# A change to a kernel

A Trainium2 kernel in raw Bass. Each change is traced through the code before it is run; then its result is given, and at the end why.

## The inputs

From the reference program:

~~~python
kernel_name = 'mk_gnn_preln_d1_gnn_r8_25a263'
_drawn_inputs = setup_inputs
def setup_inputs(seed: int=0):
    np.random.seed(seed)
    _w = jnp.asarray
    def _rec_inputs():
        import jax
        import jax.numpy as jnp
        _gk = jax.random.key(seed)
        x = -0.0001006 + 1 * jax.random.normal(jax.random.fold_in(_gk, 1), (6250, 96), jnp.float32)
        _s = jax.random.randint(jax.random.fold_in(_gk, 2), (100000,), 0, 6250, jnp.int32)
        _d = jax.random.randint(jax.random.fold_in(_gk, 3), (100000,), 0, 6250, jnp.int32)
        _loop = jnp.arange(6250, dtype=jnp.int32)
        src = jnp.concatenate([_s, _d, _loop])
        dst = jnp.concatenate([_d, _s, _loop])
        _o = jnp.argsort(dst, stable=True)
        src = src[_o]
        dst = dst[_o]
        edge_attr_96 = -4.21973e-05 + 0.999841 * jax.random.normal(jax.random.fold_in(_gk, 12), (206250, 96), jnp.float32)
        return (x, src, dst, edge_attr_96)
    x, src, dst, edge_attr_96 = _rec_inputs()
    def _L0_gnn_setup():
        import jax, jax.numpy as jnp
        import numpy as np
        N_NODES = 6250
        N_EDGES = 100000
        EMB = 96
        HID = 2 * EMB
        key = jax.random.key(seed)
        ks = jax.random.split(key, 8)
        h = jax.random.normal(ks[0], (N_NODES, EMB), dtype=jnp.float32)
        edge_attr = jax.random.normal(ks[1], (N_EDGES, EMB), dtype=jnp.float32)
        src = jax.random.randint(ks[2], (N_EDGES,), 0, N_NODES, dtype=jnp.int32)
        dst = jax.random.randint(ks[3], (N_EDGES,), 0, N_NODES, dtype=jnp.int32)
        W1 = jax.random.normal(ks[4], (EMB, HID), dtype=jnp.float32) * (1.0 / np.sqrt(EMB))
        b1 = jnp.zeros((HID,), dtype=jnp.float32)
        W2 = jax.random.normal(ks[5], (HID, EMB), dtype=jnp.float32) * (1.0 / np.sqrt(HID))
        b2 = jnp.zeros((EMB,), dtype=jnp.float32)
        eps = jnp.zeros((1,), dtype=jnp.float32)
        return {'h': h, 'edge_attr': edge_attr, 'src': src, 'dst': dst, 'W1': W1, 'b1': b1, 'W2': W2, 'b2': b2, 'eps': eps}
    _L0_gnn_all = _L0_gnn_setup()
    _L0_gnn_in = {k: v for k, v in _L0_gnn_all.items() if k in ('W1', 'b1', 'W2', 'b2', 'eps')}
    del _L0_gnn_all
    return {'x': x, 'src': src, 'dst': dst, 'edge_attr_96': edge_attr_96, 'L0_gnn_W1': _L0_gnn_in['W1'], 'L0_gnn_b1': _L0_gnn_in['b1'], 'L0_gnn_W2': _L0_gnn_in['W2'], 'L0_gnn_b2': _L0_gnn_in['b2'], 'L0_gnn_eps': _L0_gnn_in['eps']}
def setup_inputs(seed=0):
    import zlib
    import numpy as np
    out = dict(_drawn_inputs(seed))
    spreads = {'L0_gnn_b1': (0.0, 0.8), 'L0_gnn_b2': (0.0, 0.8)}
    factors = {}
    for name, (base, spread) in spreads.items():
        noise = np.random.default_rng([zlib.crc32(name.encode()), seed]).standard_normal(out[name].shape)
        drawn = base * np.exp(spread * noise) if base else spread * noise
        out[name] = jnp.asarray(drawn.astype(out[name].dtype))
    for name, factor in factors.items():
        out[name] = (out[name] * factor).astype(out[name].dtype)
    return out
~~~

## The kernel

This version passes the check below. Parts that the changes do not touch are left out, as marked.

~~~python
from contextlib import ExitStack
import concourse.bass as bass
from concourse import mybir
F32 = mybir.dt.float32
I32 = mybir.dt.int32
F16 = mybir.dt.float16
ALU = mybir.AluOpType
ACT = mybir.ActivationFunctionType
AX_X = mybir.AxisListType.X
P = 128
STEP = 32
TILE_NODES = 2
TPB = P // TILE_NODES
CHUNK = 16
CHUNKS = TPB // CHUNK
OCT = 8
OCTS = TPB // OCT
GROUP = 32
GROUPS = P // GROUP
GT = 10
TURN = 3
OBS = 4
WINS = 3
WINDOW = P // STEP
SPREAD = 64
SCALE = 4096.0
EDGES_AFTER = 2
RELU_AFTER = 4
SLOTS_AFTER = (10, 2, 0, 6, 10, 8, 4, 9)
SLOTS_FIRST = 0
GATHERED = 5
ATTACHED = (12, 20, 26, 32, 40)
TAIL_CUTS = (8, 18, 34)
FETCH_ROWS = 12
SOURCES_AT = (12, 20, 26)
STORE_LAG = 7
KEYS_AFTER = 24
DEVIATION_AT = (15, 24)
SCALAR_H = 46
RES_FIRST = 40
RES_ROWS = 8
def build(nc, x, src, dst, edge, w1, b1, w2, b2, eps, out):
    N, C = x.shape
    E = src.shape[0]
    H = w1.shape[1] // C
    NT = -(-N // P)
    NM = NT - GATHERED
    NLAST = N - (NT - 1) * P
    ZW = NT * TILE_NODES
    UNDER_H = NT - GROUPS * GT
    SAMPLES = -(-E // STEP)
    PAIRS = -(-NT // 2)
    MPAIRS = -(-NM // 2)
    GE = P * GT
    ELAST = E - GE
    GCOLS = PAIRS * 2 * GROUPS
    assert 0 < UNDER_H < GROUPS * GT and RES_FIRST == GROUPS * GT
    SLOT_CUTS = [sum(SLOTS_AFTER[:o]) for o in range(OCTS + 1)]
    assert SLOT_CUTS[OCTS] == NT
    assert ZW % 2 == 0 and NT <= SPREAD and len(ATTACHED) == GATHERED and not any(a % 2 for a in ATTACHED) and ATTACHED[-1] <= NM - 3
    DP = 126
    DW = 1632
    DK = DW // STEP
    DREST = E - DP * DW
    assert 0 < DREST < DW and DW % STEP == 0 and P * DK >= SAMPLES + WINDOW
    LASTROW = SAMPLES
    MAXR = -(-SAMPLES // 4) + 1
    HALF = 24
    FAR = 32767
    OUT_AT = P
    GATHERED_OUT_AT = 2 * P
    TURN_AT = 2 * P
    with ExitStack() as ctx:
        def sb(name, shape, dt=F32):
            return ctx.enter_context(nc.sbuf_tensor(name, shape, dt))
        def pb(name, shape, dt=F32):
            return ctx.enter_context(nc.psum_tensor(name, shape, dt))
        def sem(name):
            return ctx.enter_context(nc.semaphore(name))
        keys_dram = nc.dram_tensor("packed_keys", [P * DK, STEP * 2], I32).ap()
        h_dram = nc.dram_tensor("h_rows", [NT * P, 2 * C], F16).ap()
        x_sb = sb("x_sb", [P, NT, C])
        hl = sb("hl", [P, NT, 2 * C], F16)
        adj_home = sb("adj", [P, 2, NT, P], F16)
        adj = [adj_home[:, k, :, :] for k in range(2)]
        edge_home = sb("edges", [P, TURN, GROUPS, GT, C])
        edges = [edge_home[:, k, :, :, :] for k in range(TURN)]
        dst_sb = [sb(f"dst{k}", [P, GROUPS, GT], I32) for k in range(TURN)]
        gather_home = sb("gathered_edges", [P, 2, GROUPS, GT, C])
        gathered = [gather_home[:, k, :, :, :] for k in range(2)]
        gather_rows = [gathered[k].rearrange("p g t c -> p (g t c)").bitcast(F16).rearrange("p (g t c) -> p g t c", g=GROUPS, t=GT) for k in range(2)]
        assert GATHERED * GROUPS * GT <= 5 * DK
        sources_home = sb("sources", [P, 5 * DK], I32)
        gather_src = sources_home[:, 0:GATHERED * GROUPS * GT].rearrange("p (j g t) -> p j g t", j=GATHERED, g=GROUPS)
        gather_hot = sb("gather_hot", [P, GROUPS * GT, GROUP])
        hot_words = gather_hot[:, :, :].rearrange("p t w -> p (t w)")
        taken = [0]
        def early_words(count):
            taken[0] += count
            assert taken[0] <= GROUPS * GT * GROUP
            return hot_words[:, taken[0] - count:taken[0]]
        gather_hot16 = sb("gather_hot16", [P, GROUPS * GT, GROUP], F16)
        gather_rel16 = sb("gather_rel16", [P, GROUPS, GT, 2], F16)
        z_home = sb("z", [P, CHUNKS, CHUNK, ZW], F16)
        lo_home = sb("lo_hot", [P, CHUNKS, CHUNK, P], F16)
        z = [z_home[:, k, :, :] for k in range(CHUNKS)]
        lo_hot = [lo_home[:, k, :, :] for k in range(CHUNKS)]
        hot = [sb(f"hot{k}", [P, GROUPS * GT, GROUP]) for k in range(2)]
        hot16 = sb("hot16", [P, GROUPS * GT, GROUP], F16)
        rel16 = sb("rel16", [P, GROUPS, GT, 2], F16)
        rel = sb("rel", [P, GROUPS, GT])
# ... lines 112 to 119 left out
        D = scratch[0][:, 0:DW + 1]
        S = scratch[1][:, 0:DW]
# ... lines 122 to 126 left out
        CONSTS_AT = 6 * NT + 2 * GCOLS
# ... lines 128 to 134 left out
        SH = PAIRS + 1
# ... lines 136 to 180 left out
        hid = sb("hid", [C + 1, H, P])
        ob = [sb(f"ob{k}", [P, C]) for k in range(OBS)]
        gather_agg = sb("gather_agg", [P, C])
        gather_aggT = sb("gather_aggT", [C, P])
        gather_hid = sb("gather_hid", [C + 1, H, P])
        gather_ob = sb("gather_ob", [P, C])
        zeros = sb("zeros", [P, P], F16)
        spare = sb("spare", [P, 1])
# ... lines 189 to 253 left out
        out_done = sem("out_done")
        out_ready = sem("out_ready")
        out_stored = [sem(f"out_stored{k}") for k in range(OBS)]
        first_rel = sem("first_rel")
        first_hot = sem("first_hot")
# ... lines 259 to 268 left out
        gather_out_done = sem("gather_out_done")
        gather_out_ready = sem("gather_out_ready")
        gather_stored = sem("gather_stored")
        g_start = sem("g_start")
        g_row = sem("g_row_chain")
# ... lines 274 to 282 left out
        g_z = sem("g_z_ready")
        g_oct_done = sem("g_oct_done")
        g_oct_read = sem("g_oct_read")
        g_slots_done = sem("g_slots_done")
        g_sums = sem("g_sums_ready")
        g_aggT_done = sem("g_aggT_done")
        g_aggT = sem("g_aggT_ready")
        g_hid_done = sem("g_hid_done")
        g_hid = sem("g_hid_ready")
        g_out_done = sem("g_out_done")
        g_out_ready = sem("g_out_ready")
        g_stored = sem("g_out_stored")
        ROWS = [slice(0, HALF), slice(HALF, NT)]
        THIRDS = [slice(0, 16), slice(16, 32), slice(32, NT)]
        RES = [(RES_FIRST, NT)] + [(t, t + RES_ROWS) for t in range(0, RES_FIRST, RES_ROWS)]
        def all_stored(engine):
            for k in range(OBS):
                engine.wait_ge(out_stored[k], 16 * len(range(k, NM, OBS)))
            engine.wait_ge(gather_stored, 16 * GATHERED)
        def edges_after(b):
            return EDGES_AFTER if b else 1
        def attached(b):
            return ATTACHED.index(b) if b in ATTACHED else None
        RUNS = []
        for b in range(NM):
            RUNS.append(b)
            if b in ATTACHED:
                RUNS.append(NM + ATTACHED.index(b))
        def run_of(b):
            return RUNS.index(b)
        def runs_until(b):
            return RUNS.index(b) + 1
        def gathered_buffer(j):
            return (j + 1) % 2
        def edge_rows(b):
            return edges[run_of(b) % TURN]
        block = ctx.enter_context(nc.Block())
        @block.sync
        def _(sp):
            sp.wait_ge(d_clear, 1)
            sp.dma_start(D[0:DP, :], bass.AP(dst.tensor, 0, [[DW, DP], [1, DW + 1]])).then_inc(d_in, 16)
            sp.dma_start(D[DP:DP + 1, 0:DREST], dst[DP * DW:E].rearrange("(o k) -> o k", o=1)).then_inc(d_in, 16)
            sp.wait_ge(s_clear, 1)
            sp.dma_start(S[0:DP, :], src[0:DP * DW].rearrange("(p k) -> p k", k=DW)).then_inc(s_in, 16)
            sp.dma_start(S[DP:DP + 1, 0:DREST], src[DP * DW:E].rearrange("(o k) -> o k", o=1)).then_inc(s_in, 16)
            sp.dma_start(x_sb[:, 0:HALF, :], x[0:HALF * P, :].rearrange("(t p) c -> p t c", p=P)).then_inc(x_in[0], 16)
            sp.dma_start(x_sb[:, HALF:NT - 1, :], x[HALF * P:(NT - 1) * P, :].rearrange("(t p) c -> p t c", p=P)).then_inc(x_in[1], 16)
            sp.wait_ge(x_clear, 1)
            sp.dma_start(x_sb[0:NLAST, NT - 1, :], x[(NT - 1) * P:N, :]).then_inc(x_in[1], 16)
            sp.wait_ge(words_ready, 1)
            sp.wait_ge(lows_ready, 1)
            sp.dma_start(keys_dram.rearrange("(p k) e -> p (k e)", p=P), packed.rearrange("p e two -> p (e two)")).then_inc(keys_stored, 16)
            with nc.allow_non_contiguous_dma(reason="bias of 192 values to columns"):
                sp.dma_start(b1_sb[:, :], b1.rearrange("(j c) -> c j", c=C)).then_inc(w_in, 16)
            sp.dma_start(w1_sb[:, :, :], w1.rearrange("k (j c) -> k j c", c=C)).then_inc(w_in, 16)
            sp.dma_start(w2_sb[0:C, :, :], w2.rearrange("(j k) c -> k j c", k=C)).then_inc(w_in, 16)
            sp.dma_start(w2_sb[C:C + 1, 0, :], b2.rearrange("(o c) -> o c", o=1)).then_inc(w_in, 16)
            sp.dma_start(eps_sb[:, :], eps.partition_broadcast(P)).then_inc(w_in, 16)
            def load(s):
                starts = []
                for g in range(GROUPS):
                    at = RUNS[s] * GROUPS + g
                    starts.append(sp.value_load(e_tab[0:1, at:at + 1], min_val=0, max_val=ELAST))
                    sp.dma_start(dst_sb[s % TURN][:, g, :], dst[bass.ds(starts[g], GE)].rearrange("(p t) -> p t", t=GT)).then_inc(ids_in[s % TURN], 16)
                for g in range(GROUPS):
                    sp.dma_start(edges[s % TURN][:, g, :, :], edge[bass.ds(starts[g], GE), :].rearrange("(p t) c -> p t c", t=GT)).then_inc(edges_in[s % TURN], 16)
            def load_sources(j):
                for g in range(GROUPS):
                    at = (NM + j) * GROUPS + g
                    e0 = sp.value_load(e_tab[0:1, at:at + 1], min_val=0, max_val=ELAST)
                    sp.dma_start(gather_src[:, j, g, :], src[bass.ds(e0, GE)].rearrange("(p t) -> p t", t=GT)).then_inc(gather_src_in[j], 16)
            def store_h(k):
                t0, t1 = ROWS[k].start, ROWS[k].stop
                sp.wait_ge(hl_ready, k + 1)
                sp.dma_start(h_dram[t0 * P:t1 * P, :].rearrange("(t p) c -> p t c", p=P), hl[:, t0:t1, :]).then_inc(h_stored, 16)
            def store(b):
                rows = min(P, N - b * P)
                sp.wait_ge(out_ready, b + 1)
                sp.dma_start(out[b * P:b * P + rows, :], ob[b % OBS][0:rows, :]).then_inc(out_stored[b % OBS], 16)
            def store_gathered(j):
                b = NM + j
                rows = min(P, N - b * P)
                sp.wait_ge(gather_out_ready, j + 1)
                sp.dma_start(out[b * P:b * P + rows, :], gather_ob[0:rows, :]).then_inc(gather_stored, 16)
            sp.wait_ge(tab_ready, 1)
            load(0)
            load(1)
            load(2)
            store_h(0)
            for s in range(TURN, NT):
                sp.wait_ge(edges_done, s - TURN + 1)
                load(s)
                if s == TURN:
                    load_sources(0)
                    store_h(1)
                if s == TURN + 1:
                    load_sources(1)
                if RUNS[s] >= NM:
                    continue
                b = RUNS[s]
                if b in SOURCES_AT:
                    load_sources(SOURCES_AT.index(b) + 2)
                if b >= STORE_LAG:
                    store(b - STORE_LAG)
                if attached(b - STORE_LAG) is not None:
                    store_gathered(attached(b - STORE_LAG))
            for b in range(NM - STORE_LAG, NM + 1):
                if attached(b) is not None and b >= NM - 1:
                    store_gathered(attached(b))
                if b == NM:
                    continue
                store(b)
                if attached(b) is not None and b < NM - 1:
                    store_gathered(attached(b))
            sp.wait_ge(need_ready, 1)
            passes = sp.value_load(need_i[0:1, 3:4], min_val=1, max_val=MAXR)
            all_stored(sp)
            at = sp.alloc_register("edge_row")
            total_passes = sp.alloc_register("sync_passes")
            sp.reg_mov(total_passes, 0)
            value = sp.alloc_register("sync_wait_value")
            def reached(signal, count):
                sp.reg_mov(value, count)
                sp.wait_ge(need_ready, 1)
                sp.wait_ge(signal, value)
            def general_block(b, rows):
                with sp.Fori(0, passes) as r:
                    n = sp.snap(total_passes, min_val=0, max_val=NT * MAXR)
                    reached(g_edges_done, n)
                    for g in range(GROUPS):
                        e0 = sp.value_load(e_gen[0:1, bass.ds(b * GROUPS + g, 1)], min_val=0, max_val=ELAST)
                        sp.reg_mov(at, e0 + r * GE)
                        sp.reg_alu(at, at, ELAST, ALU.min)
                        e1 = sp.snap(at, min_val=0, max_val=ELAST)
                        sp.dma_start(dst_sb[0][:, g, :], dst[bass.ds(e1, GE)].rearrange("(p t) -> p t", t=GT)).then_inc(g_ids_in, 16)
                        sp.dma_start(edges[0][:, g, :, :], edge[bass.ds(e1, GE), :].rearrange("(p t) c -> p t c", t=GT)).then_inc(g_edges_in, 16)
                    sp.reg_add(total_passes, total_passes, 1)
                reached(g_out_ready, b + 1)
                sp.dma_start(out[bass.ds(b * P, rows), :], ob[0][0:rows, :]).then_inc(g_stored, 16)
                reached(g_stored, (b + 1) * 16)
            with sp.If(passes > 1):
                with sp.Fori(0, NT - 1) as b:
                    general_block(b, P)
                general_block(NT - 1, NLAST)
        @block.gpsimd
        def _(pool):
            nc.gpsimd.iota(iota_i[:, :], [[1, P]], base=0, channel_multiplier=0).then_inc(iotas, 1)
            nc.gpsimd.iota(diff_i[:, :], [[1, P]], base=0, channel_multiplier=-1).then_inc(iotas, 1)
            nc.gpsimd.iota(z_marks_i[:, :], [[1, NT], [SPREAD, TILE_NODES]], base=0, channel_multiplier=0).then_inc(iotas, 1)
            nc.gpsimd.iota(base_i[:, :], [[SPREAD * TILE_NODES * P, PAIRS]], base=0, channel_multiplier=SPREAD * TILE_NODES).then_inc(iotas, 1)
            nc.gpsimd.iota(gbase_i[:, :], [[GROUP, GCOLS]], base=0, channel_multiplier=0).then_inc(iotas, 1)
            nc.gpsimd.iota(place_i[:, :], [[1, GT]], base=0, channel_multiplier=GT).then_inc(iotas, 1)
            nc.gpsimd.memset(ones[:, :], 1.0).then_inc(iotas, 1)
            pool.wait_ge(iotas, 7)
            nc.gpsimd.tensor_copy(gbase[:, :], gbase_i[:, :])
            nc.gpsimd.tensor_copy(place[:, :], place_i[:, :])
            nc.gpsimd.tensor_copy(base[:, :], base_i[:, :]).then_inc(bases_ready, 1)
            pool.wait_ge(bases_ready, 1)
            def window(index, to, done):
                nc.gpsimd.indirect_dma_start(out=to[:, :, :].rearrange("p e two -> p (e two)"), out_offset=None, in_=keys_dram,
                                             in_offset=bass.IndirectOffsetOnAxis(ap=index, axis=0)).then_inc(done, 16)
            def fetch(q):
                if q >= WINS:
                    pool.wait_ge(turned, q - WINS + 1)
                window(row_i[:, q:q + 1], win[q % WINS], win_in[q % WINS])
            pool.wait_ge(hist_done, 1)
            pool.wait_ge(words_ready, 1)
            nc.gpsimd.tensor_tensor(steps, D[0:DP + 1, 1:DW + 1], D[0:DP + 1, 0:DW], ALU.subtract).then_inc(steps_ready, 1)
            pool.wait_ge(row_ready, 1)
            pool.wait_ge(keys_stored, 16)
            for q in range(WINS):
                fetch(q)
            pool.wait_ge(w_in, 16 * 5)
            nc.gpsimd.tensor_scalar(eps_sb[:, :], eps_sb[:, :], 1.0, None, ALU.add).then_inc(eps_ready, 1)
            fetch(WINS)
            fetch(WINS + 1)
            pool.wait_ge(h_stored, 32)
            def gather_row(r):
                j, at = r // (GROUPS * GT), r % (GROUPS * GT)
                if j == 0:
                    if at == GROUPS * GT - UNDER_H:
                        pool.wait_ge(res_ready, 1)
                    at = (at + UNDER_H) % (GROUPS * GT)
                g, t = at // GT, at % GT
                k = gathered_buffer(j)
                if r % (GROUPS * GT) == 0:
                    pool.wait_ge(gather_src_in[j], 16 * GROUPS)
                    if j == 1:
                        pool.wait_ge(res_ready, len(RES))
# ... lines 472 to 477 left out
            for r in range(GATHERED * GROUPS * GT):
                if r and r % FETCH_ROWS == 0 and fetched < MPAIRS:
                    fetch(fetched)
                    fetched += 1
# ... lines 482 to 490 left out
            def reached(signal, count):
                pool.reg_mov(value, count)
                pool.wait_ge(need_ready, 1)
                pool.wait_ge(signal, value)
            ROW_OPS = 2
            def general_block(b):
# ... lines 497 to 499 left out
                with pool.Fori(0, passes) as r:
                    n = pool.snap(total_passes, min_val=0, max_val=NT * MAXR)
                    nc.gpsimd.memset(spare[:, :], 0.0).then_inc(g_row, 1)
                    reached(g_row, n * (ROW_OPS + 1) + 1)
                    nc.gpsimd.tensor_scalar(xrow[:, :], xrow[:, :], 4.0, float(LASTROW), ALU.add, ALU.min).then_inc(g_row, 1)
                    reached(g_row, n * (ROW_OPS + 1) + 2)
                    nc.gpsimd.tensor_copy(xrow_i[:, :], xrow[:, :]).then_inc(g_row, 1)
# ... lines 507 to 517 left out
        def _(v):
            link = [0]
            def chain(ins):
                link[0] += 1
                ins.then_inc(link_done, 1)
                v.wait_ge(link_done, link[0])
# ... lines 524 to 539 left out
            def one_hots(out, keys, marks, tiles, width):
                return nc.vector.tensor_tensor(
                    out.rearrange("p t (w two) -> p t w two", two=2),
                    marks[0:out.shape[0], 0:width].rearrange("p (o w two) -> p o w two", o=1, two=2).broadcast_to([out.shape[0], tiles, width // 2, 2]),
                    keys.rearrange("p t (o two) -> p t o two", o=1).broadcast_to([out.shape[0], tiles, width // 2, 2]), ALU.is_equal)
            def moments(t0, t1):
                for t in range(t0, t1):
                    last = nc.vector.bn_stats(bn[:, t, :], x_sb[:, t, :])
                return last
            def variance(k):
                sl = THIRDS[k]
                parts = [bn[:, sl, c:c + 1].rearrange("p t o -> p (t o)") for c in range(6)]
                both, apart, spread = (stat[:, c, sl] for c in range(3))
                nc.vector.tensor_tensor(both, parts[1], parts[4], ALU.add)
                nc.vector.tensor_tensor(spread, parts[2], parts[5], ALU.add)
                chain(nc.vector.tensor_tensor(apart, parts[1], parts[4], ALU.subtract))
                chain(nc.vector.tensor_tensor(apart, apart, apart, ALU.mult))
                chain(nc.vector.scalar_tensor_tensor(spread, apart, C / 4.0, spread, ALU.mult, ALU.add))
                nc.vector.tensor_scalar(spread, spread, 1.0 / C, 1e-5, ALU.mult, ALU.add).then_inc(var_ready, 1)
            def normal(k):
                v.wait_ge(std_ready, k + 1)
                chain(nc.vector.reciprocal(rstd[:, THIRDS[k]], rstd[:, THIRDS[k]]))
                nc.vector.scalar_tensor_tensor(shift[:, THIRDS[k]], stat[:, 0, THIRDS[k]], -0.5, rstd[:, THIRDS[k]],
                                               ALU.mult, ALU.mult).then_inc(norm_ready, 1)
            def rest_of_h():
                v.wait_ge(norm_ready, 3)
                for t in range(SCALAR_H, NT):
                    last = nc.vector.tensor_scalar(h_sb[:, t, :], x_sb[:, t, :], rstd[:, t:t + 1], shift[:, t:t + 1], ALU.mult, ALU.add)
                chain(last)
                nc.vector.tensor_scalar(h_sb[:, SCALAR_H:NT, :], h_sb[:, SCALAR_H:NT, :], 0.0, None, ALU.max).then_inc(h_rest, 1)
            def low_part(k):
                v.wait_ge(h_ready, k + 1)
                if k == 1:
                    v.wait_ge(h_rest, 1)
                v.wait_ge(high_ready, k + 1)
                nc.vector.scalar_tensor_tensor(hl[:, ROWS[k], C:2 * C], h_sb[:, ROWS[k], :], SCALE, hl[:, ROWS[k], 0:C],
                                               ALU.mult, ALU.subtract).then_inc(hl_ready, 1)
# ... lines 577 to 612 left out
            chain(nc.vector.tensor_scalar(e_raw[:, :], oct_ps[:, 0, 0:GCOLS], float(STEP), None, ALU.mult))
            nc.vector.tensor_scalar(e_tab[:, :], e_raw[:, :], float(ELAST), None, ALU.min).then_inc(tab_ready, 1)
            nc.vector.tensor_copy(reach_row[:, :], key_ps[0:1, 2 * P:3 * P]).then_inc(spread_read, 1)
            chain(moments(26, 32))
            variance(1)
            def pick(q):
                v.wait_ge(win_in[q % WINS], (q // WINS + 1) * 16)
                if q >= 2:
                    v.wait_ge(turned, q - 1)
                nc.vector.tensor_scalar(keyT[q % 2][:, :], win[q % WINS][:, :, 0], base[:, q:q + 1], 1.0 / SPREAD, ALU.subtract, ALU.mult).then_inc(keys_ready, 1)
# ... lines 623 to 628 left out
            def passes_needed():
                v.wait_ge(spread_read, 2)
                nc.vector.tensor_scalar(row[:, :], row[:, :], keep[:, 0:1], None, ALU.mult)
                chain(nc.vector.tensor_scalar(e_raw[:, :], e_raw[:, :], keep[:, 0:1], None, ALU.mult))
                nc.vector.tensor_scalar(e_gen[:, :], e_raw[:, :], float(ELAST), None, ALU.min)
                chain(nc.vector.tensor_tensor(span[:, 0:GCOLS - 1], ends[:, 1:GCOLS], span[:, 0:GCOLS - 1], ALU.subtract))
                nc.vector.tensor_reduce(need[:, 1:2], span[:, 0:GCOLS - 1], AX_X, ALU.max)
# ... lines 636 to 644 left out
                chain(nc.vector.tensor_tensor(need[:, 0:1], need[:, 0:1], need[:, 1:2], ALU.max))
                nc.vector.tensor_scalar(need_i[:, 3:4], need[:, 0:1], float(MAXR), None, ALU.min).then_inc(need_ready, 1)
            def residual(piece):
                rows = slice(*RES[piece])
                if piece == 0:
                    v.wait_ge(eps_ready, 1)
                    v.wait_ge(hl_ready, 2)
                nc.vector.scalar_tensor_tensor(x_sb[:, rows, :], h_sb[:, rows, :], eps_sb[:, 0:1], x_sb[:, rows, :],
                                               ALU.mult, ALU.add).then_inc(res_ready, 1)
            def keep_sorted():
                v.wait_ge(falls_done, 1)
                nc.vector.tensor_scalar(keep[:, :], mlp_ps[:, 2 * PAIRS:2 * PAIRS + 1], 0.0, None, ALU.is_equal).then_inc(keep_ready, 1)
            def relative(ids, at, done, value):
                nc.vector.tensor_tensor(rel[:, :, :], ids[:, :, :],
                                        gbase[:, at].rearrange("p (g o) -> p g o", o=1).broadcast_to([P, GROUPS, GT]),
                                        ALU.subtract).then_inc(done, 1)
                v.wait_ge(done, value)
            def compare():
                return nc.vector.tensor_tensor(
                    hot[0][:, :, :],
                    iota_w[:, :].rearrange("p (o w) -> p o w", o=1).broadcast_to([P, GROUPS * GT, GROUP]),
                    rel[:, :, :].rearrange("p g (t o) -> p (g t) o", o=1).broadcast_to([P, GROUPS * GT, GROUP]), ALU.is_equal)
            def first_hots():
                v.wait_ge(ids_in[0], 16 * GROUPS)
                relative(dst_sb[0], slice(0, GROUPS), first_rel, 1)
                compare().then_inc(first_hot, 1)
            def edge_hots(b):
                s = run_of(b)
                v.wait_ge(ids_in[s % TURN], (s // TURN + 1) * (16 * GROUPS))
                if b >= 2:
                    v.wait_ge(hot_ready, b - 1)
                nc.vector.tensor_tensor(rel16[:, :, :, :],
                                        dst_sb[s % TURN][:, :, :].rearrange("p g (t o) -> p g t o", o=1).broadcast_to([P, GROUPS, GT, 2]),
                                        gbase[:, b * GROUPS:(b + 1) * GROUPS].rearrange("p (g o q) -> p g o q", o=1, q=1).broadcast_to([P, GROUPS, GT, 2]),
                                        ALU.subtract).then_inc(rel_ready, 1)
                v.wait_ge(rel_ready, b)
                one_hots(hot16[:, :, :], rel16[:, :, :, :].rearrange("p g t two -> p (g t) two"), iota_z, GROUPS * GT, GROUP).then_inc(narrow_ready, 1)
            def chunk(b, c):
                at = TPB * (b % 2) + CHUNK * c
                if b >= 1:
                    v.wait_ge(oct_done, b * OCTS + (2 * c + 2 - OCTS))
                one_hots(z[c], key2[b // 2 % 2][:, 0, at:at + CHUNK, :], z_marks, CHUNK, ZW)
                one_hots(lo_hot[c], key2[b // 2 % 2][:, 1, at:at + CHUNK, :], iota_z, CHUNK, P).then_inc(z_ready, 1)
            def finish(b):
                v.wait_ge(out_done, b + 1)
                if b < RES_FIRST:
                    v.wait_ge(res_ready, 2 + b // RES_ROWS)
                if b >= OBS:
                    v.wait_ge(out_stored[b % OBS], 16 * (b // OBS))
                nc.vector.tensor_tensor(ob[b % OBS][:, :], x_sb[:, b, :], mlp_ps[:, OUT_AT:OUT_AT + C], ALU.add).then_inc(out_ready, 1)
            def gathered_hots(j):
                s = run_of(NM + j)
                v.wait_ge(ids_in[s % TURN], (s // TURN + 1) * (16 * GROUPS))
                if j >= 1:
                    v.wait_ge(edges_done, runs_until(NM + j - 1))
                nc.vector.tensor_tensor(gather_rel16[:, :, :, :],
                                        dst_sb[s % TURN][:, :, :].rearrange("p g (t o) -> p g t o", o=1).broadcast_to([P, GROUPS, GT, 2]),
                                        gbase[:, (NM + j) * GROUPS:(NM + j + 1) * GROUPS].rearrange("p (g o q) -> p g o q", o=1, q=1).broadcast_to([P, GROUPS, GT, 2]),
                                        ALU.subtract).then_inc(gather_rel, 1)
                v.wait_ge(gather_rel, j + 1)
                one_hots(gather_hot16[:, :, :], gather_rel16[:, :, :, :].rearrange("p g t two -> p (g t) two"), iota_z, GROUPS * GT, GROUP).then_inc(gather_narrow, 1)
            def join_gathered(j):
                v.wait_ge(edges_done, runs_until(NM + j))
                if j >= 1:
                    v.wait_ge(gather_aggT_done, j)
                nc.vector.tensor_reduce(gather_agg[:, :], agg_ps[ATTACHED[j] % 2][:, 2 * C:4 * C].rearrange("p (two c) -> p c two", two=2), AX_X, ALU.add).then_inc(gather_agg_read, 1)
            def join(k):
                return nc.vector.tensor_reduce(agg[:, :], agg_ps[k][:, 0:2 * C].rearrange("p (two c) -> p c two", two=2), AX_X, ALU.add)
            def next_join(n):
                v.wait_ge(agg_done, n + 1)
                if n >= 1:
                    v.wait_ge(aggT_done, n)
                join(n % 2).then_inc(sums_ready, 1)
            def finish_gathered(j):
                v.wait_ge(gather_out_done, j + 1)
                if j >= 1:
                    v.wait_ge(gather_stored, 16 * j)
                nc.vector.tensor_tensor(gather_ob[:, :], x_sb[:, NM + j, :], mlp_ps[:, GATHERED_OUT_AT:GATHERED_OUT_AT + C], ALU.add).then_inc(gather_out_ready, 1)
            for b in range(NM):
                if b == 1:
# ... lines 725 to 728 left out
                chunk(b, 0)
                if attached(b - 1) is not None:
                    join_gathered(attached(b - 1))
                if b == 0:
                    normal(2)
                    rest_of_h()
                    first_hots()
                if b == 2:
                    keep_sorted()
                if b % 2 == 0 and b // 2 + 1 < MPAIRS:
                    pick(b // 2 + 1)
                chunk(b, 1)
                if 1 <= b < NM - 1 and attached(b) is None:
                    edge_hots(b + 1)
                if attached(b) is not None:
                    gathered_hots(attached(b))
                if b >= 4:
                    finish(b - 4)
                if attached(b - 3) is not None:
                    finish_gathered(attached(b - 3))
                if b >= 2:
                    next_join(b - 2)
                if b == 1:
                    low_part(1)
                for c in range(2, CHUNKS):
                    chunk(b, c)
                    if (b == 0 or attached(b) is not None) and c == CHUNKS - 1:
                        edge_hots(b + 1)
                if 2 <= b < 2 + len(RES):
                    residual(b - 2)
            passes_needed()
            finish(NM - 4)
            if attached(NM - 3) is not None:
                finish_gathered(attached(NM - 3))
            next_join(NM - 2)
            finish(NM - 3)
# ... lines 765 to 772 left out
            def reached(signal, count):
                v.reg_mov(value, count)
                v.wait_ge(need_ready, 1)
                v.wait_ge(signal, value)
            REL_OPS = 4
            def general_block(b):
# ... lines 779 to 806 left out
                reached(g_out_done, b + 1)
                nc.vector.tensor_tensor(ob[0][:, :], x_sb[:, bass.ds(b, 1), :].rearrange("p o c -> p (o c)"),
                                        mlp_ps[:, OUT_AT:OUT_AT + C], ALU.add).then_inc(g_out_ready, 1)
            with v.If(passes > 1):
                all_stored(v)
                with v.Fori(0, NT) as b:
                    general_block(b)
        @block.scalar
        def _(act):
            def copy_keys(out, first, tiles):
                return nc.scalar.activation(
                    out[:, :, 0:tiles, :],
                    key_ps[:, 0:2 * P].rearrange("p (a t o) -> p a t o", a=2, o=1)[:, :, first:first + tiles, :].broadcast_to([P, 2, tiles, 2]),
                    ACT.Copy)
            def next_keys(q):
                act.wait_ge(turned, q + 1)
                if q >= 2:
                    act.wait_ge(z_ready, (2 * q - 2) * CHUNKS)
                copy_keys(key2[q % 2], 0, 2 * TPB).then_inc(key_read, 1)
            def read_octet(k, o):
                return nc.scalar.activation(
                    adj[k][:, :, 2 * OCT * o:2 * OCT * (o + 1)].rearrange("p h (t q) -> p t h q", q=2),
                    oct_ps[:, o % 2, :].rearrange("p (t w) -> p t w", w=P)[:, :, 0:ZW].rearrange("p t (h q) -> p t h q", q=2),
                    ACT.Copy, scale=1.0 / SCALE)
            def take_turned(to, at, scale):
                return nc.scalar.activation(to[:, :], key_ps[0:C, at:at + P], ACT.Copy, scale=scale)
            def relu(to, at):
                for j in range(H):
                    last = nc.scalar.activation(to[0:C, j, :], key_ps[0:C, at + P * j:at + P * (j + 1)], ACT.Relu, bias=b1_sb[:, j:j + 1])
                return last
            act.wait_ge(split_ready, 1)
            nc.scalar.activation(packed_lo, S_lo.rearrange("p (e o) -> p e o", o=1).broadcast_to([P, DW, 2]), ACT.Copy).then_inc(lows_ready, 1)
            def deviation(k):
                act.wait_ge(var_ready, k + 1)
                nc.scalar.activation(rstd[:, THIRDS[k]], stat[:, 2, THIRDS[k]], ACT.Sqrt).then_inc(std_ready, 1)
            def high_part(k):
                act.wait_ge(h_ready, k + 1)
                if k == 1:
                    act.wait_ge(h_rest, 1)
                nc.scalar.activation(hl[:, ROWS[k], 0:C], h_sb[:, ROWS[k], :], ACT.Copy, scale=SCALE).then_inc(high_ready, 1)
            deviation(0)
            act.wait_ge(falls_clear, 1)
            act.wait_ge(steps_ready, 1)
            nc.scalar.activation(steps.bitcast(F32), steps, ACT.Relu, scale=-1.0, accum_out=falls[:, 0:1]).then_inc(falls_ready, 1)
            for t in range(SCALAR_H):
                if t in DEVIATION_AT:
                    deviation(DEVIATION_AT.index(t) + 1)
                for k in range(3):
                    if t == THIRDS[k].start:
                        act.wait_ge(norm_ready, k + 1)
                last = nc.scalar.activation(h_sb[:, t, :], x_sb[:, t, :], ACT.Relu, bias=shift[:, t:t + 1], scale=rstd[:, t:t + 1])
                if t + 1 == HALF:
                    last.then_inc(h_ready, 1)
                if t + 1 == KEYS_AFTER:
                    next_keys(0)
                if t + 1 == HALF:
                    high_part(0)
            last.then_inc(h_ready, 1)
            high_part(1)
            act.wait_ge(w_in, 16 * 5)
            def next_turned(n):
                act.wait_ge(aggT_done, n + 1)
                take_turned(aggT, TURN_AT, 1.0).then_inc(aggT_ready, 1)
            def next_relu(n):
                act.wait_ge(hid_done, n + 1)
                if n >= 1:
                    act.wait_ge(out_done, n)
                relu(hid, TURN_AT).then_inc(hid_ready, 1)
            def next_hots(b):
                act.wait_ge(narrow_ready, b)
                if b >= 2:
                    act.wait_ge(edges_done, runs_until(b - 2))
                nc.scalar.activation(hot[b % 2][:, :, :], hot16[:, :, :], ACT.Copy).then_inc(hot_ready, 1)
            def gathered_hots(j):
                act.wait_ge(gather_narrow, j + 1)
                if j >= 1:
                    act.wait_ge(edges_done, runs_until(NM + j - 1))
                nc.scalar.activation(gather_hot[:, :, :], gather_hot16[:, :, :], ACT.Copy, scale=SCALE).then_inc(gather_wide, 1)
            for b in range(NM):
                here, behind = attached(b), attached(b - 1)
                for o in range(OCTS):
                    act.wait_ge(oct_done, b * OCTS + (o + 1))
                    read_octet(b % 2, o).then_inc(oct_read, 1)
                    if o == edges_after(b):
                        if b >= 2:
                            act.wait_ge(aggT_done, b - 1)
                        if b % 2 == 0 and b // 2 + 1 < MPAIRS:
                            next_keys(b // 2 + 1)
                        if behind is not None:
                            act.wait_ge(gather_aggT_done, behind + 1)
                            take_turned(gather_aggT, 0, 1.0 / SCALE).then_inc(gather_aggT_ready, 1)
                        if b >= 2:
                            next_turned(b - 2)
                        if here is not None:
                            gathered_hots(here)
                        if 1 <= b < NM - 1:
                            next_hots(b + 1)
                    if o == RELU_AFTER:
                        if b >= 2:
                            next_relu(b - 2)
                        if behind is not None:
                            act.wait_ge(gather_hid_done, behind + 1)
                            relu(gather_hid, 0).then_inc(gather_hid_ready, 1)
                if b == 0:
                    next_hots(1)
            for n in range(NM - 2, NM):
                next_turned(n)
                next_relu(n)
            act.wait_ge(need_ready, 1)
            passes = act.value_load(need_i[0:1, 3:4], min_val=1, max_val=MAXR)
            total_passes = act.alloc_register("scalar_passes")
            act.reg_mov(total_passes, 0)
            def general_block(b, half):
                with act.Fori(0, passes):
                    n = act.snap(total_passes, min_val=0, max_val=NT * MAXR)
                    act.wait_ge(g_turned, n + 1)
                    act.wait_ge(g_z, n * CHUNKS)
                    copy_keys(key2[0], TPB * half, TPB).then_inc(g_key_read, 1)
                    act.wait_ge(g_slots_done, n)
                    for o in range(OCTS):
                        act.wait_ge(g_oct_done, n * OCTS + (o + 1))
                        read_octet(0, o).then_inc(g_oct_read, 1)
                    act.reg_add(total_passes, total_passes, 1)
                act.wait_ge(g_aggT_done, b + 1)
                take_turned(aggT, TURN_AT, 1.0).then_inc(g_aggT, 1)
                act.wait_ge(g_hid_done, b + 1)
                relu(hid, TURN_AT).then_inc(g_hid, 1)
            with act.If(passes > 1):
                all_stored(act)
                with act.Fori(0, PAIRS - 1) as q:
                    general_block(q * 2, 0)
                    general_block(q * 2 + 1, 1)
                general_block(NT - 1, 0)
        @block.tensor
        def _(pe):
            pe.wait_ge(consts, 1)
            pe.wait_ge(sample_hot, 1)
            for k in range(DK):
                last = nc.tensor.matmul(key_ps[:, 0:PAIRS], slo[:, k, :], shi[:, k, 0:PAIRS], start=(k == 0), stop=(k == DK - 1))
            last.then_inc(hist_done, 1)
            pe.wait_ge(hist_ready, 1)
            nc.tensor.matmul(key_ps[0:PAIRS, P:2 * P], hist[:, :], ones[:, :], start=True, stop=True).then_inc(total_done, 1)
            pe.wait_ge(total_ready, 1)
            for a, tri in ((0, below), (1, upto)):
                nc.tensor.matmul(mlp_ps[:, PAIRS * a:PAIRS * (a + 1)], tri, hist[:, :], start=True, stop=False)
                last = nc.tensor.matmul(mlp_ps[:, PAIRS * a:PAIRS * (a + 1)], total, below[0:PAIRS, 0:PAIRS], start=False, stop=True)
            last.then_inc(cnt_done, 1)
            pe.wait_ge(picked_ready, 1)
            for a in range(2):
                nc.tensor.matmul(oct_ps[:, 0, 512 * a:512 * a + GCOLS], ones[:, :], picked[:, a, :, :].rearrange("p q k -> p (q k)"), start=True, stop=True)
            nc.tensor.transpose(key_ps[0:1, 2 * P:3 * P], reach1[:, :], ident[:, :]).then_inc(spread_done, 1)
            def turn_keys(k, w):
                nc.tensor.matmul(key_ps[:, 0:P], keyT[k][:, :], ident16[:, :], start=True, stop=True)
                return nc.tensor.matmul(key_ps[:, P:2 * P], win_lo[w], ident16[:, :], start=True, stop=True)
            def octet(o):
                for t in range(OCT):
                    at = OCT * (o % 2) + t
                    last = nc.tensor.matmul(oct_ps[:, o % 2, P * t:P * t + ZW], lo_hot[o // 2][:, at, :], z[o // 2][:, at, :], start=True, stop=True)
                return last
            def sum_edges(rows, hots, sums, fresh):
                for t in range(GT):
                    for g in range(GROUPS):
                        last = nc.tensor.matmul(sums[GROUP * g:GROUP * (g + 1), :], hots[:, g * GT + t, :], rows[:, g, t, :],
                                                start=fresh and t == 0, stop=False, skip_group_check=True)
                return last
            def sum_gathered_rows(rows, hots, sums):
                for t in range(GT):
                    for g in range(GROUPS):
                        nc.tensor.matmul(sums[GROUP * g:GROUP * (g + 1), :], hots[:, g * GT + t, :], rows[:, g, t, :],
                                         start=False, stop=False, skip_group_check=True)
            def sum_slots(buf, h0, h1):
                for h in range(h0, h1):
                    last = nc.tensor.matmul(agg_ps[buf][:, 0:2 * C], adj[buf][:, h, :], hl[:, h, :], start=False, stop=(h == NT - 1),
                                            skip_group_check=True)
                return last
            def turn_sums():
                return nc.tensor.transpose(key_ps[0:C, TURN_AT:TURN_AT + P], agg[:, :], ident[:, :])
            def turn_gathered():
                return nc.tensor.transpose(key_ps[0:C, 0:P], gather_agg[:, :], ident[:, :])
            def hidden(turned_sums, at):
                for j in range(H):
                    last = nc.tensor.matmul(key_ps[0:C, at + P * j:at + P * (j + 1)], w1_sb[:, j, :], turned_sums[:, :], start=True, stop=True)
                return last
            def project(hidden_values, at):
                for j in range(H):
                    last = nc.tensor.matmul(mlp_ps[:, at:at + C], hidden_values[0:C + 1 - j, j, :], w2_sb[0:C + 1 - j, j, :], start=(j == 0), stop=(j == H - 1))
                return last
            def next_keys(q):
                pe.wait_ge(keys_ready, q + 1)
                if q >= 1:
                    pe.wait_ge(key_read, q)
                turn_keys(q % 2, q % WINS).then_inc(turned, 1)
# ... lines 999 to 1001 left out
            def next_turn(n):
                pe.wait_ge(sums_ready, n + 1)
                if n >= 1:
                    pe.wait_ge(hid_ready, n)
                turn_sums().then_inc(aggT_done, 1)
            def next_hidden(n):
                pe.wait_ge(aggT_ready, n + 1)
                hidden(aggT, TURN_AT).then_inc(hid_done, 1)
            def output_free(n):
                if n >= 1:
                    pe.wait_ge(out_ready, n)
                else:
                    pe.wait_ge(keep_ready, 1)
            def next_project(n):
                pe.wait_ge(hid_ready, n + 1)
                output_free(n)
                if attached(n) is not None:
                    pe.wait_ge(gather_out_ready, attached(n) + 1)
                project(hid, OUT_AT).then_inc(out_done, 1)
            pe.wait_ge(spread_read, 2)
            for b in range(NM):
                here, behind = attached(b), attached(b - 1)
                for o in range(OCTS):
                    if o % 2 == 0:
# ... lines 1026 to 1029 left out
                    if o == edges_after(b):
                        if b >= 3:
                            pe.wait_ge(hid_ready, b - 2)
                        if attached(b - 2) is not None:
                            pe.wait_ge(gather_hid_ready, attached(b - 2) + 1)
                        if b % 2 == 0 and b // 2 + 1 < MPAIRS:
                            next_keys(b // 2 + 1)
                        if behind is not None:
                            pe.wait_ge(gather_agg_read, behind + 1)
                            turn_gathered().then_inc(gather_aggT_done, 1)
# ... lines 1040 to 1047 left out
                        sum_edges(edge_rows(b), hot[b % 2], agg_ps[b % 2][:, 0:C], True).then_inc(edges_done, 1)
                        if here is not None:
                            k, s = gathered_buffer(here), run_of(NM + here)
                            pe.wait_ge(gather_narrow, here + 1)
# ... lines 1052 to 1055 left out
                            sum_edges(edge_rows(NM + here), gather_hot, agg_ps[b % 2][:, 2 * C:3 * C], False).then_inc(edges_done, 1)
                        if b % 2 == 0 and b // 2 + 1 < MPAIRS:
                            pe.wait_ge(key_read, b // 2 + 2)
                        if behind is not None:
                            pe.wait_ge(aggT_ready, b - 1)
                            pe.wait_ge(gather_aggT_ready, behind + 1)
                            hidden(gather_aggT, 0).then_inc(gather_hid_done, 1)
                        if b >= 2:
                            next_hidden(b - 2)
                        if attached(b - 2) is not None:
                            output_free(b - 3)
                            project(gather_hid, GATHERED_OUT_AT).then_inc(gather_out_done, 1)
                        if b >= 3:
                            next_project(b - 3)
                    if b >= 1 and SLOTS_AFTER[o]:
                        if o == SLOTS_FIRST:
                            pe.wait_ge(oct_read, b * OCTS)
                            if behind is not None:
                                pe.wait_ge(gather_agg_read, behind + 1)
                        if b == 1 and SLOT_CUTS[o] < HALF:
                            pe.wait_ge(hl_ready, 1 if SLOT_CUTS[o + 1] <= HALF else 2)
                        elif b == 1:
# ... lines 1078 to 1130 left out
_INS = ["x", "src", "dst", "edge_attr_96", "L0_gnn_W1", "L0_gnn_b1", "L0_gnn_W2", "L0_gnn_b2", "L0_gnn_eps"]
def kernel(**inputs):
# ... lines 1133 to 1137 left out
    for name in _INS:
        a = np.ascontiguousarray(inputs[name])
        arrays[f"in_{name}"] = a
        args.append(nc.dram_tensor(f"in_{name}", a.shape, mybir.dt.from_np(a.dtype), kind="ExternalInput").ap())
    out = nc.dram_tensor("out", inputs["x"].shape, F32, kind="ExternalOutput").ap()
# ... lines 1143 to 1146 left out
~~~

## The check

Each version is built for the chip and then run in the instruction-level simulator with its race detector on. The run must end, and the outputs must be finite and agree with the reference within bounds. A version can fail by a data race, a semaphore race, a deadlock, NaN or inf, wrong values, a read of memory that it has not written, or a refusal by the build. The simulator fills memory that was never written with NaN and refuses most reads of bytes that still belong to an earlier tile. The race detector takes semaphore waits and drains, with what follows from them, as order. Queue order serves between TensorE's matmuls and transposes, except in the row-tile case below; on another engine it does not order a compute instruction's write after an earlier compute instruction's read, whatever the distance. It also counts as data races, when nothing orders them, two engines on one PSUM bank and 32-partition quadrant, reads included; two matmuls from different row tiles of one tiling mode into one bank and quadrant; and two Pool instructions in which different Q7 cores both read or both write the same 16 partitions, the cores being counted from each operand's start partition. A wait on an engine's compute instruction covers its earlier compute instructions. Most reads of SBUF or PSUM bytes last written under another tensor's name are refused, padding included.

## Change 1, to the kernel above

~~~diff
--- before.py
+++ after.py
@@ -33,7 +33,7 @@
 TAIL_CUTS = (8, 18, 34)
 FETCH_ROWS = 12
 SOURCES_AT = (12, 20, 26)
-STORE_LAG = 7
+STORE_LAG = 5
 KEYS_AFTER = 24
 DEVIATION_AT = (15, 24)
 SCALAR_H = 46
@@ -355,15 +355,6 @@
                 t0, t1 = ROWS[k].start, ROWS[k].stop
                 sp.wait_ge(hl_ready, k + 1)
                 sp.dma_start(h_dram[t0 * P:t1 * P, :].rearrange("(t p) c -> p t c", p=P), hl[:, t0:t1, :]).then_inc(h_stored, 16)
-            def store(b):
-                rows = min(P, N - b * P)
-                sp.wait_ge(out_ready, b + 1)
-                sp.dma_start(out[b * P:b * P + rows, :], ob[b % OBS][0:rows, :]).then_inc(out_stored[b % OBS], 16)
-            def store_gathered(j):
-                b = NM + j
-                rows = min(P, N - b * P)
-                sp.wait_ge(gather_out_ready, j + 1)
-                sp.dma_start(out[b * P:b * P + rows, :], gather_ob[0:rows, :]).then_inc(gather_stored, 16)
             sp.wait_ge(tab_ready, 1)
             load(0)
             load(1)
@@ -382,18 +373,6 @@
                 b = RUNS[s]
                 if b in SOURCES_AT:
                     load_sources(SOURCES_AT.index(b) + 2)
-                if b >= STORE_LAG:
-                    store(b - STORE_LAG)
-                if attached(b - STORE_LAG) is not None:
-                    store_gathered(attached(b - STORE_LAG))
-            for b in range(NM - STORE_LAG, NM + 1):
-                if attached(b) is not None and b >= NM - 1:
-                    store_gathered(attached(b))
-                if b == NM:
-                    continue
-                store(b)
-                if attached(b) is not None and b < NM - 1:
-                    store_gathered(attached(b))
             sp.wait_ge(need_ready, 1)
             passes = sp.value_load(need_i[0:1, 3:4], min_val=1, max_val=MAXR)
             all_stored(sp)
@@ -882,6 +861,15 @@
                 if j >= 1:
                     act.wait_ge(edges_done, runs_until(NM + j - 1))
                 nc.scalar.activation(gather_hot[:, :, :], gather_hot16[:, :, :], ACT.Copy, scale=SCALE).then_inc(gather_wide, 1)
+            def store(b):
+                rows = min(P, N - b * P)
+                act.wait_ge(out_ready, b + 1)
+                nc.scalar.dma_start(out[b * P:b * P + rows, :], ob[b % OBS][0:rows, :]).then_inc(out_stored[b % OBS], 16)
+            def store_gathered(j):
+                b = NM + j
+                rows = min(P, N - b * P)
+                act.wait_ge(gather_out_ready, j + 1)
+                nc.scalar.dma_start(out[b * P:b * P + rows, :], gather_ob[0:rows, :]).then_inc(gather_stored, 16)
             for b in range(NM):
                 here, behind = attached(b), attached(b - 1)
                 for o in range(OCTS):
@@ -909,9 +897,17 @@
                             relu(gather_hid, 0).then_inc(gather_hid_ready, 1)
                 if b == 0:
                     next_hots(1)
+                if b >= STORE_LAG:
+                    store(b - STORE_LAG)
+                if attached(b - STORE_LAG) is not None:
+                    store_gathered(attached(b - STORE_LAG))
             for n in range(NM - 2, NM):
                 next_turned(n)
                 next_relu(n)
+            for b in range(NM - STORE_LAG, NM):
+                store(b)
+                if attached(b) is not None:
+                    store_gathered(attached(b))
             act.wait_ge(need_ready, 1)
             passes = act.value_load(need_i[0:1, 3:4], min_val=1, max_val=MAXR)
             total_passes = act.alloc_register("scalar_passes")
~~~

### Trace

1. The hunks, in order.
 - `STORE_LAG` goes from 7 to 5.
 - `store` and `store_gathered` leave the SP block. They read `ob[b % OBS]` and `gather_ob`, wait on `out_ready` and `gather_out_ready`, and increment `out_stored[k]` and `gather_stored`.
 - Their calls in SP's load loop and SP's tail loop go.
 - The same two helpers appear in the ACT block, with `act.wait_ge` and `nc.scalar.dma_start`.
 - The calls now sit at the end of each ACT block iteration, and a tail `range(NM - STORE_LAG, NM)` follows the last `next_turned`/`next_relu` pair.

2. Constants. N=6250 gives NT=49, NM=44, NLAST=106, OBS=4. `ATTACHED` is (12,20,26,32,40), and the gathered blocks are 44..48.

3. Is every block stored exactly once? The ACT loop at b=5 stores 0, at b=20 stores 15 and at b=43 stores 38. The tail stores 39..43. For gathered blocks, `attached(b - 5)` hits at b=17, 25, 31 and 37 for j=0..3. j=4 would need b=45, so it falls to the tail at b=40. Negative arguments such as `attached(-5)` give None. That is 44 + 5 stores. Each `out_stored[k]` ends at 16*11=176 and `gather_stored` at 80, which is what `all_stored` asks. Gathered block 48 has 106 rows. The counts agree.

4. Legality. A plain SBUF-to-DRAM copy without cast, issued from ACT, is an HWDGE DMA according to the Trainium skill on DMA. `ob` and `gather_ob` are in SBUF and F32; `out` is F32 too. Each completion adds 16. Closed.

5. Does the store read finished bytes? `finish(n)` writes `ob[n % 4]` on DVE and increments `out_ready` once, reaching n+1. `store(n)` has `act.wait_ge(out_ready, b + 1)` with b=n before issuing. DVE is the only incrementer printed for `out_ready`. `gather_ob` has the matching `act.wait_ge(gather_out_ready, j + 1)`. The reads are ordered.

6. Is `ob` overwritten while its store still reads? `finish(b)` for b>=4 waits `out_stored[b % OBS]` at `16 * (b // OBS)`. finish(4) waits slot 0 at 16, meaning store 0 has landed. finish(43) waits slot 3 at 160: stores 3,7,...,39 are ten. Could two DMAs on one slot semaphore be in flight and blur the count? store(n+4) needs `out_ready` n+5, which comes from finish(n+4), and that already waited for store(n) in full. The same holds for `gather_stored`: finish_gathered(j) waits 16*j. No mixed increments arise, and now a single queue feeds each semaphore.

7. Can ACT's new wait stall the pipeline for ever? At the end of ACT iteration b, store(b-5) wants `out_ready` b-4, from finish(b-5), which DVE runs in its iteration b-1. Before that point ACT has read octet 7 of block b, for which `oct_done` reaches 8b+8. That octet uses `lo_hot[3]` and `z[3]`, which DVE writes in chunk(b,3), later in its program than finish(b-4). So finish(b-5) has already been issued ahead of work that ACT has consumed. At b=5: chunk(5,3) comes after finish(1), and store(0) needs only finish(0). At b=20: store(15), with finish(16) already passed. store_gathered at b=17 wants finish_gathered(0), done in DVE iteration 15. These waits are met almost at once.

8. Can DVE wait on a store that ACT has not reached? In DVE iteration b, finish(b-4) needs store(b-8), issued at the end of ACT iteration b-3. At b=8 that is store 0 at the end of ACT 5. ACT 5 needs finish(0) from DVE 4 and DVE's chunks of block 5, all before DVE 8. At b=43 finish(39) needs store(35), at ACT 40. finish_gathered(j) runs at `ATTACHED[j]`+3: 23, 29, 35, 43. It needs the previous gathered store from ACT 17, 25, 31, 37. All are earlier.

9. The tail is the delicate part, since ACT puts stores 39..43 behind next_relu(43). finish(40) needs store(36) from ACT 41, finish(41) needs store(37) from ACT 42, and finish(42) needs store(38) from ACT 43. Only finish(43) needs store(39), a tail store. Could something before relu(43) depend on finish(43)? next_turned(43) needs `aggT_done` 44, hence `sums_ready` 44. next_relu(43) needs `hid_done` 44 and `out_done` 43. project(42) needs `output_free(42)`, that is `out_ready` 42 from finish(41). finish(43) itself waits `out_done` 44, hence project(43), hence `hid_ready` 44 from relu(43). So it must come after next_join(43) in any working order of the unprinted DVE tail (lines 765 to 772). store(39) waits for finish(39) alone, in DVE iteration 43. No cycle.

10. What did SP lose? Its waits on `out_ready` and `gather_out_ready` inside the load loop are gone. Was a load relying on them? `load(s)` refills `edges[s % 3]` and `dst_sb[s % 3]` after `edges_done` s-2, i.e. runs 0..s-3 consumed. At s=3 it waits for 1, at s=48 for 46. `edges_done` for a run follows the hots PE consumed, which follow DVE's reading of `dst_sb` through `first_rel`, `rel_ready` or `gather_rel`. The slot refill is covered by its own wait.

11. Does `load_sources` race now? At b=12, 20, 26 it writes `gather_src[:, j]` for j=2,3,4, disjoint 40-column strips. Their earlier tenants in `sources_home` lie in unprinted early code. j=0 and j=1 are already loaded at s=3 and 4, before any old store, after `edges_done` 1 and 2. The later strips keep `edges_done` waits of at least 10, behind the early chain through `tab_ready`, DVE, ACT and PE. The printed lines show no reader that only the dropped waits ordered. `gather_row` is partly left out and is not needed for this.

12. End of kernel and the general path. SP still runs `all_stored(sp)`, so the last ACT-issued DMAs are awaited before the kernel ends. If passes exceed 1, SP's rewrite of `out`, `edges[0]` and `ob[0]` comes after those counts. The counts follow the ACT issue, `out_ready`, `out_done` and PE's reads. DVE and ACT call `all_stored` too, and ACT does so after issuing every store, so it cannot wait on itself.

13. Names: `b = RUNS[s]` and `SOURCES_AT` still serve in SP's loop. `store` and `store_gathered` are defined in ACT before their first call. Register use does not change.

14. Weighing: no access loses its order, and no wait closes a cycle. The riskiest new piece is ACT's tail store(39), on which finish(43) depends. It is closed by `v.wait_ge(out_done, b + 1)`, which already puts finish(43) behind relu(43), and by finish(39) lying in iteration 43. The buffer reuse is closed by `v.wait_ge(out_stored[b % OBS], 16 * (b // OBS))`. The forecast is a pass, with the unprinted tail as the residual doubt.

Verdict before the run: it passes the check (chance of passing: 94 in 100).

### Result

The version passed the check. It also gave the right result on a Trainium2 chip.

## Why change 1 passed

A near version deadlocked:

~~~text
DeadlockException: Deadlock detected!
simulate(): machine quiescent with 42 timeline(s) still parked — deadlock:
  core 0 I-10114: parked on SemWait { wait: SyncWait { sync_type: semaphore, id: 164, ant_name: Some("aggT_done"), wait_mode: sem_ge_imm, wait_value: Some(44), wait_reg: None }, receive_overhead_ns: 8 }
  core 0 I-18847: parked on SemWait { wait: SyncWait { sync_type: semaphore, id: 169, ant_name: Some("out_ready"), wait_mode: sem_ge_imm, wait_value: Some(42), wait_reg: None }, receive_overhead_ns: 29 }
~~~

From that version to this one:

~~~diff
--- before.py
+++ after.py
@@ -34,5 +34,5 @@
 FETCH_ROWS = 12
 SOURCES_AT = (12, 20, 26)
-STORE_LAG = 7
+STORE_LAG = 5
 KEYS_AFTER = 24
 DEVIATION_AT = (15, 24)
~~~

The easiest place to break is the end of the ACT queue. The code's rule is that `finish(b)` waits `out_stored[b % OBS]` at `16 * (b // OBS)`, so it needs `store(b - 4)` to have landed. ACT issues in program order, and its tail stores stand behind `next_turned(43)` and `next_relu(43)`.

`STORE_LAG = 5` puts `store(37)` in ACT iteration 42 and `store(38)` in iteration 43. `finish(41)` and `finish(42)` therefore need nothing from the tail. `finish(43)` does need `store(39)`, but its own `v.wait_ge(out_done, b + 1)` already places it after `relu(43)`.

With 7, the loop's last store is 36. `finish(41)` waits `out_stored[1]` at 160, the tenth store of that slot, which is `store(37)` in the tail. The message shows a wait for `aggT_done` 44, likely ACT in `next_turned(43)`. It also shows a wait for `out_ready` 42, likely PE in `output_free(42)` before `project(42)`. PE's turn of sums 43 likely stands behind that wait; its place is in left-out lines. The cycle is ACT on PE, PE on `finish(41)`, and `finish(41)` on `store(37)` behind ACT. The constant is the only line that differs.

The trace in hindsight. Step 9 decided it: it took finish(40) to finish(43) against the ACT iteration of each needed store and tied `project(42)` to `out_ready` 42. That is the wait in the near version's message.

Step 12 is false in "SP's rewrite of `out`, `edges[0]` and `ob[0]`": SP only reads `ob[0]`, in `sp.dma_start(out[bass.ds(b * P, rows), :], ob[0][0:rows, :])`, and DVE writes it in its general block. The conclusion stands, since DVE also calls `all_stored`.

The recounted values in the other steps hold. Steps 9 and 11 touched left-out lines, the DVE tail and the early use of `sources_home`. The pass settles both doubts for the checker, and the chip run gave the right result.

To carry over. When lagged stores move onto a compute engine's in-order queue, check at the loop's end which buffer reuse waits for a store left to the tail, and whether the compute instructions queued before that tail need the reuse first.
